# A change to a kernel

A Trainium2 kernel in raw Bass. Each change is traced through the code before it is run; then its result is given, and at the end why.

## The inputs

From the reference program:

~~~python
kernel_name = 'mk_xattn_ffn_d2_seqx_r8_94d4c2'
~~~

The reference program's inputs, by name, type and shape:

~~~text
x: float32 [4, 256, 256]
ctx_2048: float32 [4, 256, 256]
mask_BxSxS2_ff0: float32 [4, 256, 256]
L0_ffn_w_gate_up: float32 [2048, 256]
L0_ffn_w_proj: float32 [256, 1024]
L1_xattn_wq: float32 [256, 256]
L1_xattn_bq: float32 [256]
L1_xattn_wk: float32 [256, 256]
L1_xattn_bk: float32 [256]
L1_xattn_wv: float32 [256, 256]
L1_xattn_bv: float32 [256]
L1_xattn_wo: float32 [256, 256]
L1_xattn_bo: float32 [256]
L1_ffn_ln_w: float32 [256]
L1_ffn_ff_ln_w: float32 [256]
L1_ffn_wq: float32 [256, 2048]
L1_ffn_wk: float32 [256, 512]
L1_ffn_wv: float32 [256, 512]
L1_ffn_wo: float32 [2048, 256]
L1_ffn_wg: float32 [256, 16]
L1_ffn_w1: float32 [16, 256, 256]
L1_ffn_w3: float32 [16, 256, 256]
L1_ffn_w2: float32 [16, 256, 256]
~~~

## The kernel

This version passes the check below. Parts that the changes do not touch are left out, as marked.

~~~python
import concourse.bass as bass
from concourse import mybir
from contextlib import ExitStack
F32 = mybir.dt.float32
F16 = mybir.dt.float16
BF16 = mybir.dt.bfloat16
I32 = mybir.dt.int32
U16 = mybir.dt.uint16
ALU = mybir.AluOpType
ACT = mybir.ActivationFunctionType
AX = mybir.AxisListType
P = 128
B, S, D = 4, 256, 256
TOKENS = B * S
T = TOKENS // P
KB = D // P
TB = S // P
CHUNK = 512
CHUNKS = TOKENS // CHUNK
TC = CHUNK // P
LN_EPS = 1e-5
FP8_MAX = 448.0
FP8_LEAST_NORMAL = 2.0 ** -6
FP8_ROUND = 1.5 * 2.0 ** 20
INT_ROUND = 1.5 * 2.0 ** 23
ACT_EPS, W_EPS = 1e-4, 1e-6
# ... lines 27 to 30 left out
FFN_EPS = 1.1920928955078125e-07
PIECES = 3
SUMS = PIECES * 4
XH, XD = 16, 16
SLOT = 32
XG = XH * SLOT // P
XU = XG * TB
NH, NG, HD = 32, 8, 64
GH = NH // NG
AU = NG * TB
QF = NH * HD
OB = QF // P
NE = 16
TOP_K = 4
WS = 64.0
NEG = -1e30
ARENA = 32768
def build(nc, a, out):
    top = ExitStack()
    with top:
        def sb(name, shape, dt):
            return top.enter_context(nc.sbuf_tensor(name, shape, dt))
        def sem(name):
            return top.enter_context(nc.semaphore(name))
        x = sb("x", [P, T, D], F32)
        xn = sb("xn", [P, T, D], F32)
        work = sb("work", [P, T, D], F32)
# ... lines 58 to 62 left out
        ident = sb("ident", [P, P], F32)
# ... lines 64 to 92 left out
        bk = sb("bk", [P, XG], F32)
        bv = sb("bv", [P, D], F32)
# ... lines 95 to 111 left out
        arena = sb("arena", [P, ARENA], F32)
        def carver(at, end):
            def carve(shape, dt):
                nonlocal at
                size = 1
                for n in shape:
                    size *= n
                words = size * (4 if dt in (F32, I32) else 2) // 4
                assert at + words <= end, (at, words, end)
                v = arena[:, at:at + words]
                at += words
                if dt != F32:
                    v = v.bitcast(dt)
                names = "abcd"[:len(shape)]
                if len(shape) > 1:
                    v = v.rearrange(f"p ({' '.join(names)}) -> p {' '.join(names)}",
                                    **{n: s for n, s in zip(names, shape)})
                return v
            return carve
# ... lines 131 to 147 left out
        wo_hi = carver(18432, 20480)([OB, D], F16)
        wo_lo = carver(9216, 11264)([OB, D], F16)
        ckv = carver(29696, 31744)
        wkv_hi = ckv([2, KB, NG * HD], F16)
        wkv_lo = ckv([2, KB, NG * HD], F16)
        stage = carver(5120, 9216)([2, 2048], F32)
        c1 = carver(0, 5120)
        qy = c1([XG, S], F32)
        ky = c1([XG, S], F32)
        kh = c1([XG, S], F16)
        kl = c1([XG, S], F16)
        qh = c1([XG, S], F16)
        qs = c1([XG, S], F16)
        xv = c1([TB, D], F32)
        mask = c1([TB, S], F32)
        c2 = carver(20480, 29696)
        masked = c2([2, 4, S], F32)
        xp = c2([2, 4, S], F32)
        xpt = c2([2, TB, 4 * P], F32)
        xmax = c2([4, 4], F32)
        xnm = c2([4, 4], F32)
        xsum = c2([4, 4], F32)
        xrec = c2([4, 4], F32)
        c3 = carver(0, 9216)
        o_tok = c3([TB, QF], F32)
        qt = c3([NH, S], F16)
        kat = c3([NG, S], F16)
        c4 = carver(11264, 14336)
        kbt = c4([NG, S], F16)
# ... lines 177 to 204 left out
        ps = top.enter_context(nc.psum_tensor("ps", [P, 8, 512], F32))[:, :, :]
# ... lines 206 to 251 left out
        fw_ready = sem("fw_ready")
        bq4_ready = sem("bq4_ready")
        mask_loaded = sem("mask_loaded")
# ... lines 255 to 258 left out
        xk_y = sem("xk_y")
        xq_h = sem("xq_h")
        xq_ready = sem("xq_ready")
        xk_h = sem("xk_h")
        xk_ready = sem("xk_ready")
        xv_ready = sem("xv_ready")
        x_scores = sem("x_scores")
        x_masked = sem("x_masked")
        x_max = sem("x_max")
        x_exp = sem("x_exp")
        x_pt_trans = sem("x_pt_trans")
        x_pt = sem("x_pt")
        x_o = sem("x_o")
        x_rec = sem("x_rec")
        x_o_read = sem("x_o_read")
        xo_out = sem("xo_out")
        xo_added = sem("xo_added")
        proj = sem("proj")
        rope_parts = sem("rope_parts")
        roped = sem("roped")
        tok_hi = sem("tok_hi")
# ... lines 280 to 314 left out
        FW = 5
        FW_DMAS = [1, 1, 2, 1, 1]
        FW_AT = [2, 4, 6, 9, 11]
        def bank_like(bank, dst):
            if len(dst.shape) == 2:
                return ps[:, bank, :]
            return ps[:, bank, :].rearrange("p (k d) -> p k d", k=KB)
        def heads_bank(bank):
            return ps_h[:, bank, :].rearrange("p (h q) -> p h q", q=P)
        def stage_parts(a, i):
            st = stage[:, i % 2, :]
            if i < 2:
                return [(st, a["wq"].rearrange("(k p) h -> k p h", p=P)[i])]
            if i == 2:
                halves = st.rearrange("p (w k h) -> p w k h", w=2, k=KB)
                return [(halves[:, j, :, :], a[n].rearrange("(k p) h -> p k h", p=P)) for j, n in enumerate(("wk", "wv"))]
            o = (i - 3) * (OB // 2)
            return [(st.rearrange("p (o d) -> p o d", d=D),
                     a["wo"].rearrange("(o p) d -> p o d", p=P)[:, o:o + OB // 2, :])]
        def stage_target(i, hi):
            if i < 2:
                return (wq_hi if hi else wq_lo)[:, i, :]
            if i == 2:
                return (wkv_hi if hi else wkv_lo).rearrange("p w k h -> p (w k h)")
            o = (i - 3) * (OB // 2)
            return (wo_hi if hi else wo_lo)[:, o:o + OB // 2, :].rearrange("p o d -> p (o d)")
        def stage_wait(eng, i):
            eng.wait_ge(stage_loaded[i % 2], 16 * sum(FW_DMAS[i % 2:i + 1:2]))
        def load_expert(sp, a, e, slot):
            for j, name in enumerate(("w1", "w3", "w2")):
                sp.dma_start(e32[slot][:, j, :].rearrange("p (k h) -> p k h", k=KB),
                             a[name].rearrange("e (k p) h -> e p k h", p=P)[e]).then_inc(e_loaded[slot], 16)
        @block.sync
        def _(sp):
# ... lines 349 to 356 left out
            sp.dma_start(below[:, :, :], a["below"].partition_broadcast(P)).then_inc(const_loaded, 16)
            sp.dma_start(bv[:, :], a["bv"].partition_broadcast(P)).then_inc(const_loaded, 16)
            sp.dma_start(bo[:, :], a["bo"].partition_broadcast(P)).then_inc(const_loaded, 16)
            sp.dma_start(ctx32, a["ctx_t"].rearrange("b (k p) n -> p b k n", p=P)).then_inc(ctx_loaded, 16)
# ... lines 361 to 376 left out
            with sp.Fori(0, B) as b:
                sp.wait_ge(x_masked, b * XU)
                sp.dma_start(mask, a["mask"].rearrange("b (t p) l -> b p t l", p=P)[b]).then_inc(mask_loaded, 16)
            sp.wait_ge(x8w_transposed, 3)
# ... lines 381 to 390 left out
        CONSTS = 15 * 16
        @block.gpsimd
        def _(pool):
            steps = 0
            def link(ins):
                nonlocal steps
                steps += 1
                ins.then_inc(pool_step, 1)
                pool.wait_ge(pool_step, steps)
# ... lines 400 to 403 left out
            def root_layernorm(n):
                pool.wait_ge(stats_ready, n + 1)
                link(nc.gpsimd.tensor_scalar(shifted[:, :], meanvar[:, :, 1], LN_EPS, 0.0, ALU.add, ALU.add))
                nc.gpsimd.tensor_tensor(rstd[:, :], shifted[:, :], half_neg[:, :], ALU.pow)\
                    .then_inc(rstd_ready, 1)
# ... lines 409 to 429 left out
            with pool.Fori(0, B) as b:
                pool.wait_ge(x_scores, b * XU)
                for g in range(XG):
                    pool.wait_ge(xk_h, b * XG + g + 1)
                    nc.gpsimd.tensor_tensor(kl[:, g, :], ky[:, g, :], kh[:, g, :], ALU.subtract).then_inc(xk_ready, 1)
            root_layernorm(3)
            def root_rms(n):
                pool.wait_ge(stats_ready, n + 1)
                link(nc.gpsimd.tensor_tensor(shifted[:, :], meanvar[:, :, 0], meanvar[:, :, 0], ALU.mult))
                link(nc.gpsimd.tensor_tensor(shifted[:, :], shifted[:, :], meanvar[:, :, 1], ALU.add))
                link(nc.gpsimd.tensor_scalar(shifted[:, :], shifted[:, :], LN_EPS, 0.0, ALU.add, ALU.add))
                nc.gpsimd.tensor_tensor(rstd[:, :], shifted[:, :], half_neg[:, :], ALU.pow)\
                    .then_inc(rstd_ready, 1)
# ... lines 443 to 464 left out
        def _(act):
            for i in range(PIECES):
                act.wait_ge(w0_loaded[i], 16)
                nc.scalar.activation(w_abs[:, i, :], w32[:, i, :], ACT.Abs).then_inc(w0_cast, 1)
                nc.scalar.activation(w_bf[:, i, :], w32[:, i, :], ACT.Copy).then_inc(w0_cast, 1)
            for i in range(SUMS):
                act.wait_ge(w0_sums, i + 1)
                nc.scalar.activation(w_sc[:, i // 4, (i % 4) * 512:(i % 4) * 512 + 512], ps[:, 4 + i % 4, :],
                                     ACT.Copy, scale=1.0 / 64).then_inc(w0_scale, 1)
            for k in range(KB):
                act.wait_ge(q_transposed, k + 1)
                nc.scalar.activation(q_t[:, k, :], ps_bf[:, k, :], ACT.Copy).then_inc(qt_ready, 1)
            def split_hi(m, scale):
                for c in range(CHUNKS):
                    for k in range(KB):
                        act.wait_ge(blocks_transposed, 4 * m + c * KB + k + 1)
                        nc.scalar.activation(xt_hi[:, k, c * CHUNK:(c + 1) * CHUNK], ps[:, c * KB + k, :],
                                             ACT.Identity, scale=1.0 if scale is None else scale[:, k:k + 1])\
                            .then_inc(xt_hi_ready, 1)
            split_hi(0, None)
            def h0_hi(u):
                act.wait_ge(h0_ready, u + 1)
                nc.scalar.activation(h_hi[:, u % J0, :], h0[:, u % J0, :], ACT.Copy).then_inc(h0_hi_ready, 1)
            for u in range(U0):
                act.wait_ge(gate_up, u + 1)
# ... lines 490 to 505 left out
            for i, (dst, src) in enumerate(((xwk_hi, xwk), (xwv_hi, xwv))):
                nc.scalar.activation(dst[:, :, :], src[:, :, :], ACT.Copy, scale=WS).then_inc(xw_hi_ready, 1)
            for i, dst in enumerate((xwq_hi[:, 0, :], xwq_hi[:, 1, :], xwo_hi[:, :, :])):
                act.wait_ge(x8w_transposed, i + 1)
                nc.scalar.activation(dst, bank_like(4 + i, dst), ACT.Copy, scale=WS).then_inc(xw_hi_ready, 1)
            act.wait_ge(const_loaded, CONSTS)
            nc.scalar.activation(wg_hi[:, :, :], wg[:, :, :], ACT.Copy, scale=WS).then_inc(xw_hi_ready, 1)
            split_hi(1, None)
            act.wait_ge(bq4_ready, 1)
            with act.Fori(0, B) as b:
                act.wait_ge(xq_ready, b * XG)
                act.wait_ge(xk_ready, b * XG)
                act.wait_ge(x_scores, b * XU)
                for g in range(XG):
                    act.wait_ge(xq_proj, b * XG + g // 2 * 2 + 2)
                    nc.scalar.activation(qy[:, g, :], ps[:, g // 2, (g % 2) * S:(g % 2) * S + S], ACT.Identity,
                                         bias=bq4[:, g:g + 1], scale=0.25 / WS).then_inc(xq_y, 1)
                    nc.scalar.activation(qh[:, g, :], ps[:, g // 2, (g % 2) * S:(g % 2) * S + S], ACT.Identity,
                                         bias=bq4[:, g:g + 1], scale=0.25 / WS).then_inc(xq_h, 1)
                for g in range(XG):
                    act.wait_ge(xk_proj, b * XG + g // 2 * 2 + 2)
                    nc.scalar.activation(ky[:, g, :], ps[:, 2 + g // 2, (g % 2) * S:(g % 2) * S + S], ACT.Identity,
                                         bias=bk[:, g:g + 1], scale=1.0 / (WS * WS)).then_inc(xk_y, 1)
                    nc.scalar.activation(kh[:, g, :], ps[:, 2 + g // 2, (g % 2) * S:(g % 2) * S + S], ACT.Identity,
                                         bias=bk[:, g:g + 1], scale=1.0 / (WS * WS)).then_inc(xk_h, 1)
                for u in range(XU):
                    n = b * XU + u
                    act.wait_ge(x_max, n + 1)
                    act.wait_ge(x_pt_trans, n - 1 if u >= 2 else b * XU)
                    for i in range(4):
                        nc.scalar.activation(xp[:, u % 2, i, :], masked[:, u % 2, i, :], ACT.Exp,
                                             bias=xnm[:, u % 4, i:i + 1], accum_out=xsum[:, u % 4, i:i + 1])\
                            .then_inc(x_exp, 1)
            split_hi(2, None)
            split_hi(3, ln_w)
            def token_hi(b, n):
                t, c = n // 6, n % 6
                if c == 5:
                    act.wait_ge(proj, b * 12 + n + 1)
                    nc.scalar.activation(av[:, t, :], ps[:, c, :], ACT.Copy, scale=1.0 / WS).then_inc(v_ready, 1)
                    return
                m = t * 5 + c
                act.wait_ge(roped, b * 10 + m + 1)
                y = yb[:, m % 2, :].rearrange("p (h d) -> p h d", d=HD)
                if c:
                    last = nc.scalar.activation(q2[t][:, c * 8 - 8:c * 8, 0, :], y, ACT.Copy)
                else:
                    last = nc.scalar.activation(ka[t][:, :, :, :], y.unsqueeze(2).broadcast_to([P, NG, 2, HD]), ACT.Copy)
                last.then_inc(tok_hi, 1)
            def turned_tokens(b):
                for n in range(0, 12, 2):
                    t, i = n // 6, n % 6
                    act.wait_ge(tok_transposed, b * 12 + n + 1)
                    dst = qt[:, i * 8 - 16:i * 8 - 8, t * P:(t + 1) * P] if i else kat[:, :, t * P:(t + 1) * P]
                    nc.scalar.activation(dst, heads_bank((6 + n) % 8), ACT.Copy).then_inc(qt_act, 1)
            def attend(b, more):
                def pt_second(u):
                    act.wait_ge(a_pt_trans, b * AU + u + 1)
                    if u >= 2:
                        act.wait_ge(a_o, b * AU + u - 1)
                    nc.scalar.activation(apt[:, u % 2, 1, :], ps[:, 5, :], ACT.Copy).then_inc(a_pt2, 1)
                for u in range(AU):
                    n = b * AU + u
                    L = (u % 2 + 1) * P
# ... lines 570 to 574 left out
                    for i in range(GH):
                        nc.scalar.activation(ap_[:, u % 2, i, 0:L], ps[:, (u % 2) * 2 + i // 2, (i % 2) * S:(i % 2) * S + L],
                                             ACT.Exp, bias=anm[:, u % 4, i:i + 1], scale=1.0 / 8,
                                             accum_out=asum[:, u % 4, i:i + 1]).then_inc(a_exp, 1)
                if more:
                    token_hi(b + 1, 0)
# ... lines 581 to 583 left out
                for n in range(8):
                    t, i = n // 4, n % 4
                    act.wait_ge(ot_transposed, b * 8 + n + 1)
                    nc.scalar.activation(ot_hi[t][:, i * 4:i * 4 + 4, :].rearrange("p o q -> p (o q)"),
                                         ps[:, 4 + n % 4, :], ACT.Copy).then_inc(ot_hi_ready, 1)
                if more:
                    for n in range(2, 12):
# ... lines 591 to 599 left out
            act.wait_ge(logits_shifted, 1)
            nc.scalar.activation(expw, logits, ACT.Exp).then_inc(logits_exp, 1)
            def expert_hi(i, slot):
                act.wait_ge(e_loaded[slot], 48 * (i + 1))
                act.wait_ge(m_out, (4 * i - 2 + 2 * slot) * TC)
                expert_hi_now(slot)
            def expert_hi_now(slot):
                nc.scalar.activation(e_hi[:, slot, :, :, :].rearrange("p w k h -> p (w k h)"),
                                     e32[slot].rearrange("p w h -> p (w h)"), ACT.Copy, scale=WS)\
                    .then_inc(e_hi_ready, 1)
            def act_units(i, last):
                for n in range(4):
                    for h in range(2):
                        act.wait_ge(m_hidden, (4 * i + n) * 2 + h + 1)
                        nc.scalar.activation(sg[:, h, :], ps[:, 2 * h, :], ACT.Silu, scale=1.0 / WS).then_inc(m_silu, 1)
                    for h in range(2):
                        act.wait_ge(m_act, (4 * i + n) * 2 + h + 1)
# ... lines 617 to 622 left out
            def first_second_expert():
                act.wait_ge(e_loaded[1], 48)
                expert_hi_now(1)
# ... lines 626 to 632 left out
        def _(vec):
            steps = 0
            def link(ins):
                nonlocal steps
                steps += 1
                ins.then_inc(vec_step, 1)
                vec.wait_ge(vec_step, steps)
            def statistics(n, src):
                for t in range(T):
                    last = nc.vector.bn_stats(stats[:, t, :], src[:, t, :])
                link(last)
                for t in range(T):
                    last = nc.vector.bn_aggr(meanvar[:, t, :], stats[:, t, :])
                last.then_inc(stats_ready, 1)
            def layernorm(n, signal=None):
                statistics(n, x)
                vec.wait_ge(rstd_ready, n + 1)
                for t in range(T):
                    last = nc.vector.tensor_scalar(xn[:, t, :], x[:, t, :], meanvar[:, t, 0:1], rstd[:, t:t + 1],
                                                   ALU.subtract, ALU.mult)
                if signal is None:
                    link(last)
                else:
                    last.then_inc(signal, 1)
            def rms_scale(n):
                statistics(n, xn)
                vec.wait_ge(rstd_ready, n + 1)
                for t in range(T):
                    last = nc.vector.tensor_scalar(work[:, t, :], xn[:, t, :], rstd[:, t:t + 1], None, ALU.mult)
                last.then_inc(src_ready, 1)
            def q8(src, dst, rows, am, rc, d, signal):
                link(nc.vector.tensor_reduce(am[:, 0:rows], src[:, :, :], AX.X, ALU.max, apply_absolute_value=True))
                link(nc.vector.tensor_scalar(d[:, 0:rows], am[:, 0:rows], 1.0 / 127, Q8_EPS, ALU.mult, ALU.max))
                link(nc.vector.reciprocal(rc[:, 0:rows], d[:, 0:rows]))
                for r in range(rows):
                    last = nc.vector.tensor_scalar(dst[:, r, :], src[:, r, :], rc[:, r:r + 1], 127.0, ALU.mult, ALU.min)
                link(last)
                for r in range(rows):
                    last = nc.vector.tensor_scalar(dst[:, r, :], dst[:, r, :], -127.0, INT_ROUND, ALU.max, ALU.add)
                link(last)
                for r in range(rows):
                    last = nc.vector.tensor_scalar(dst[:, r, :], dst[:, r, :], INT_ROUND, d[:, r:r + 1],
                                                   ALU.subtract, ALU.mult)
                last.then_inc(signal, 1)
            def fp8_round(v, tmp, q):
                return [
                    lambda: nc.vector.tensor_scalar(tmp.bitcast(I32), v.bitcast(I32), 0x7F800000, None,
                                                    ALU.bitwise_and),
                    lambda: nc.vector.tensor_scalar(tmp, tmp, FP8_LEAST_NORMAL, FP8_ROUND, ALU.max, ALU.mult),
                    lambda: nc.vector.tensor_tensor(v, v, tmp, ALU.add),
                    lambda: nc.vector.tensor_tensor(q, v, tmp, ALU.subtract),
                ]
            def fp8_scales(am, rc, d, eps):
                link(nc.vector.tensor_scalar(am[:, :], am[:, :], eps, None, ALU.max))
                link(nc.vector.reciprocal(rc[:, :], am[:, :]))
                nc.vector.tensor_scalar(d[:, :], am[:, :], 1.0 / FP8_MAX, None, ALU.mult)
                link(nc.vector.tensor_scalar(rc[:, :], rc[:, :], FP8_MAX, None, ALU.mult))
# ... lines 690 to 739 left out
            for i in range(PIECES):
# ... lines 741 to 747 left out
                link(nc.vector.tensor_tensor(wa, sc, w, ALU.subtract))
                nc.vector.tensor_tensor(w, w, wa, ALU.add).then_inc(w0_ready, 1)
            def split_lo(m, scale):
                for c in range(CHUNKS):
                    for k in range(KB):
                        vec.wait_ge(xt_hi_ready, 4 * m + c * KB + k + 1)
                        cols = slice(c * CHUNK, (c + 1) * CHUNK)
                        nc.vector.scalar_tensor_tensor(
                            xt_lo[:, k, cols], ps[:, c * KB + k, :],
                            1.0 if scale is None else scale[:, k:k + 1], xt_hi[:, k, cols],
                            ALU.mult, ALU.subtract).then_inc(xt_ready, 1)
            layernorm(1, src_ready)
            split_lo(0, None)
            for u in range(U0):
# ... lines 762 to 767 left out
                if u in FW_AT:
                    i = FW_AT.index(u)
                    vec.wait_ge(fw_hi_ready, i + 1)
                    nc.vector.scalar_tensor_tensor(stage_target(i, False), stage[:, i % 2, :], WS,
                                                   stage_target(i, True), ALU.mult, ALU.subtract).then_inc(fw_ready, 1)
                if u == J0 - 1:
                    vec.wait_ge(xw_loaded, 64)
# ... lines 775 to 797 left out
                nc.vector.scalar_tensor_tensor(lo, bank_like(4 + i, lo), WS, hi, ALU.mult, ALU.subtract)\
                    .then_inc(xw_ready, 1)
            vec.wait_ge(xw_hi_ready, 6)
            nc.vector.scalar_tensor_tensor(wg_lo[:, :, :], wg[:, :, :], WS, wg_hi[:, :, :], ALU.mult, ALU.subtract)\
                .then_inc(xw_ready, 1)
            split_lo(1, None)
            with vec.Fori(0, B) as b:
                vec.wait_ge(x_scores, b * XU)
                for g in range(XG):
                    vec.wait_ge(xq_h, b * XG + g + 1)
                    nc.vector.scalar_tensor_tensor(qs[:, g, :], qh[:, g, :], neg_dup[:, 0:1], qy[:, g, :],
                                                   ALU.mult, ALU.add).then_inc(xq_ready, 1)
                vec.wait_ge(xv_proj, b * TB + TB)
                for k in range(TB):
                    nc.vector.scalar_tensor_tensor(xv[:, k, :], ps[:, 4, k * D:(k + 1) * D], 1.0 / (WS * WS),
                                                   bv[:, :], ALU.mult, ALU.add).then_inc(xv_ready, 1)
                vec.wait_ge(mask_loaded, 16 * b + 16)
                for i in range(XU + 2):
                    if i < XU:
                        n = b * XU + i
                        vec.wait_ge(x_scores, n + 1)
                        vec.wait_ge(x_exp, 4 * n - 4 if i >= 2 else 4 * XU * b)
                        nc.vector.memset(spare[:, :], 0.0)
                        for h in range(4):
                            last = nc.vector.tensor_tensor_reduce(
                                masked[:, i % 2, h, :], ps[:, h, 0:S], mask[:, i % 2, :],
                                1.0, -3.4e38, ALU.add, ALU.max, xmax[:, i % 4, h:h + 1])
                        last.then_inc(x_masked, 1)
                        vec.wait_ge(x_masked, n + 1)
                        nc.vector.tensor_scalar(xnm[:, i % 4, :], xmax[:, i % 4, :], -1.0, None, ALU.mult)\
                            .then_inc(x_max, 1)
                    if 1 <= i <= XU:
                        u = i - 1
                        n = b * XU + u
                        vec.wait_ge(x_pt_trans, n + 1)
                        vec.wait_ge(x_o, n - 1 if u >= 2 else b * XU)
                        nc.vector.tensor_copy(xpt[:, u % 2, :, :], ps[:, 4:6, :]).then_inc(x_pt, 1)
                    if i >= 2:
                        u = i - 2
                        n = b * XU + u
                        g = u // TB
                        nc.vector.reciprocal(xrec[:, u % 4, :], xsum[:, u % 4, :]).then_inc(x_rec, 1)
                        vec.wait_ge(x_rec, n + 1)
                        vec.wait_ge(x_o, n + 1)
                        nc.vector.tensor_tensor(
                            work[:, b * TB + u % TB, g * 64:(g + 1) * 64].rearrange("p (h d) -> p h d", h=4),
                            ps[:, 6 + u % 2, 0:64].rearrange("p (h d) -> p h d", h=4),
                            xrec[:, u % 4, :].unsqueeze(2).broadcast_to([P, 4, XD]), ALU.mult).then_inc(x_o_read, 1)
            vec.wait_ge(x_o_read, B * XU)
            nc.vector.tensor_tensor(x[:, :, :], x[:, :, :], bo[:, :].unsqueeze(1).broadcast_to([P, T, D]), ALU.add)
            q8(work, work, T, amax, recip, dq, src_ready)
            split_lo(2, None)
            for t in range(T):
                vec.wait_ge(xo_out, t + 1)
                nc.vector.scalar_tensor_tensor(x[:, t, :], ps[:, 4 + t % 4, 0:D], 1.0 / WS, x[:, t, :],
                                               ALU.mult, ALU.add).then_inc(xo_added, 1)
            vec.wait_ge(xo_added, T)
            layernorm(3)
            rms_scale(4)
            split_lo(3, ln_w)
            def rope(b, n):
# ... lines 859 to 873 left out
                vec.wait_ge(rope_parts, b * 10 + n + 1)
                nc.vector.tensor_tensor(yb[:, n % 2, :], yb[:, n % 2, :], yr[:, n % 2, :], ALU.add).then_inc(roped, 1)
            def turned_tokens(b):
                for n in range(1, 12, 2):
                    t, i = n // 6, n % 6
                    vec.wait_ge(tok_transposed, b * 12 + n + 1)
                    dst = qt[:, i * 8 - 16:i * 8 - 8, t * P:(t + 1) * P] if i > 1 else kbt[:, :, t * P:(t + 1) * P]
                    nc.vector.tensor_copy(dst, heads_bank((6 + n) % 8)).then_inc(qt_vec, 1)
            def attend(b, more):
                for i in range(AU + 3):
                    if i < AU:
                        n = b * AU + i
                        L = (i % 2 + 1) * P
# ... lines 887 to 901 left out
                    if i >= 3:
                        u = i - 3
                        n = b * AU + u
                        g, t = u // TB, u % TB
                        nc.vector.reciprocal(arec[:, u % 4, :], asum[:, u % 4, :]).then_inc(a_rec, 1)
                        vec.wait_ge(a_rec, n + 1)
                        vec.wait_ge(a_o, n + 1)
                        nc.vector.tensor_tensor(
                            o_tok[:, t, g * GH * HD:(g + 1) * GH * HD].rearrange("p (h d) -> p h d", h=GH),
                            ps[:, 6 + u % 2, 0:GH * HD].rearrange("p (h d) -> p h d", h=GH),
                            arec[:, u % 4, :].unsqueeze(2).broadcast_to([P, GH, HD]), ALU.mult).then_inc(a_o_read, 1)
                    if more and AU <= i < AU + 2:
                        rope(b + 1, i - AU)
# ... lines 915 to 924 left out
                for t in range(TB):
                    vec.wait_ge(wo_out, b * TB + t + 1)
                    nc.vector.scalar_tensor_tensor(xn[:, b * TB + t, :], ps[:, 6 + t, 0:D], 1.0 / WS, xn[:, b * TB + t, :],
                                                   ALU.mult, ALU.add).then_inc(x4_added, 1)
                    if more:
                        for n in range(5 + 2 * t, 7 + 3 * t):
# ... lines 931 to 964 left out
            def expert_lo(i, slot):
                vec.wait_ge(e_hi_ready, 2 * i + slot + 1)
                nc.vector.scalar_tensor_tensor(e_lo[:, slot, :, :, :].rearrange("p w k h -> p (w k h)"),
                                               e32[slot].rearrange("p w h -> p (w h)"), WS,
                                               e_hi[:, slot, :, :, :].rearrange("p w k h -> p (w k h)"),
                                               ALU.mult, ALU.subtract).then_inc(e_ready, 1)
            def add_expert(i, n):
                slot, c = n // 2, n % 2
                for t in range(TC):
                    if t % 2 == 0:
                        vec.wait_ge(m_out, (4 * i + n) * TC + t + 2)
                    xs = x[:, c * TC + t, :]
                    nc.vector.scalar_tensor_tensor(
                        xs, ps[:, 4 + (n % 2) * 2 + t // 2, (t % 2) * D:(t % 2) * D + D],
                        gate[:, c * TC + t, bass.ds(2 * i + slot, 1)], xs, ALU.mult, ALU.add).then_inc(m_added, 1)
# ... lines 980 to 1003 left out
        def _(pe):
# ... lines 1005 to 1007 left out
            for i in range(SUMS):
# ... lines 1009 to 1012 left out
                mm(ps[:, 4 + i % 4, :], group_ones[:, :], w_abs[:, i // 4, (i % 4) * 512:(i % 4) * 512 + 512],
                   start=True, stop=True).then_inc(w0_sums, 1)
            pe.wait_ge(q_rounded, 1)
            for k in range(KB):
# ... lines 1017 to 1030 left out
            def transpose_tokens(m, src):
                pe.wait_ge(src_ready, m + 1)
                for c in range(CHUNKS):
                    for k in range(KB):
                        for t in range(TC):
                            last = nc.tensor.transpose(ps[:, c * KB + k, t * P:(t + 1) * P],
                                                       src[:, c * TC + t, k * P:(k + 1) * P], ident[:, :])
                        last.then_inc(blocks_transposed, 1)
# ... lines 1039 to 1081 left out
            transpose_tokens(1, work)
            def products(dst, pairs):
                n = 0
                for (ah, al), (bh, bl) in pairs:
                    for l, r in ((ah, bh), (ah, bl), (al, bh)):
                        last = mm(dst, l, r, start=(n == 0), stop=(n == 3 * len(pairs) - 1))
                        n += 1
                return last
            pe.wait_ge(xw_ready, 6)
            pe.wait_ge(xt_ready, 8)
            with pe.Fori(0, B) as b:
                pe.wait_ge(x_o_read, b * XU)
                tok = bass.ds(b * S, S)
                for g in range(XG):
                    slots = slice(g * P, (g + 1) * P)
                    products(ps[:, g // 2, (g % 2) * S:(g % 2) * S + S],
                             [((xwq_hi[:, k, slots], xwq_lo[:, k, slots]), (xt_hi[:, k, tok], xt_lo[:, k, tok]))
                              for k in range(KB)]).then_inc(xq_proj, 1)
                for g in range(XG):
                    slots = slice(g * P, (g + 1) * P)
                    products(ps[:, 2 + g // 2, (g % 2) * S:(g % 2) * S + S],
                             [((xwk_hi[:, k, slots], xwk_lo[:, k, slots]), (ct_hi[:, b, k, :], ct_lo[:, b, k, :]))
                              for k in range(KB)]).then_inc(xk_proj, 1)
                for t in range(TB):
                    rows = slice(t * P, (t + 1) * P)
                    products(ps[:, 4, t * D:(t + 1) * D],
                             [((ct_hi[:, b, k, rows], ct_lo[:, b, k, rows]), (xwv_hi[:, k, :], xwv_lo[:, k, :]))
                              for k in range(KB)]).then_inc(xv_proj, 1)
                def scores(u):
                    n, g, t = b * XU + u, u // TB, u % TB
                    if u == 0:
                        pe.wait_ge(xq_h, (b + 1) * XG)
                        pe.wait_ge(xk_h, (b + 1) * XG)
                    if t == 0:
                        pe.wait_ge(xq_ready, b * XG + g + 1)
                        pe.wait_ge(xk_ready, b * XG + g + 1)
                    if u:
                        pe.wait_ge(x_masked, n)
                    for h in range(4):
                        rows = slice(h * SLOT, (h + 1) * SLOT)
                        dst = ps[:, h, 0:S]
                        mm(dst, qs[rows, g, t * P:(t + 1) * P], kh[rows, g, :], start=True, stop=False)
                        last = mm(dst, qs[rows, g, t * P:(t + 1) * P], kl[rows, g, :], start=False, stop=True)
                    last.then_inc(x_scores, 1)
                def turn(u):
                    n = b * XU + u
                    if u == 0:
                        pe.wait_ge(xv_ready, (b + 1) * TB)
                    pe.wait_ge(x_exp, 4 * n + 4)
                    pe.wait_ge(x_pt, n)
                    for k in range(TB):
                        for h in range(4):
                            last = nc.tensor.transpose(ps[:, 4 + k, h * P:(h + 1) * P],
                                                       xp[:, u % 2, h, k * P:(k + 1) * P], ident[:, :])
                    last.then_inc(x_pt_trans, 1)
                def values(u):
                    n, g = b * XU + u, u // TB
                    pe.wait_ge(x_pt, n + 1)
                    if u >= 2:
                        pe.wait_ge(x_o_read, n - 1)
                    for h in range(4):
                        f = (g * 4 + h) * XD
                        for k in range(TB):
                            last = mm(ps[:, 6 + u % 2, h * XD:(h + 1) * XD], xpt[:, u % 2, k, h * P:(h + 1) * P],
                                      xv[:, k, f:f + XD], start=(k == 0), stop=(k == TB - 1))
                    last.then_inc(x_o, 1)
                scores(0)
                for u in range(XU):
                    if u + 1 < XU:
                        scores(u + 1)
                    turn(u)
                    if u:
                        values(u - 1)
                values(XU - 1)
            transpose_tokens(2, work)
            pe.wait_ge(xt_ready, 12)
            for t in range(T):
                rows = slice(t * P, (t + 1) * P)
                if t >= 4:
                    pe.wait_ge(xo_added, t - 3)
# ... lines 1162 to 1199 left out
            def attend(b, more):
                pe.wait_ge(qt_act, b * 6 + 6)
                pe.wait_ge(qt_vec, b * 6 + 6)
                def a_score(u):
                    n, g, t = b * AU + u, u // TB, u % TB
                    L = (t + 1) * P
                    if u >= 2:
                        pe.wait_ge(a_exp, GH * (n - 1))
                    for h in range(GH):
                        q = qt[:, g * GH + h, t * P:(t + 1) * P]
                        bank, at = (u % 2) * 2 + h // 2, (h % 2) * S
                        mm(ps[:, bank, at:at + L], q, kat[:, g, 0:L], start=True, stop=False)
                        mm(ps[:, bank, at + t * P:at + L], ident_bf[:, :], causal[:, :], start=False, stop=False)
                        last = mm(ps[:, bank, at:at + L], q, kbt[:, g, 0:L], start=False, stop=True)
                    last.then_inc(a_scores, 1)
                def a_turn(u):
                    n, t = b * AU + u, u % TB
                    pe.wait_ge(a_exp, GH * n + GH)
                    if u:
                        pe.wait_ge(a_pt, n)
                    if t and u > 1:
                        pe.wait_ge(a_pt2, b * (AU // 2) + u // 2)
                    for k in range(t + 1):
                        for h in range(GH):
                            last = nc.tensor.transpose(ps[:, 4 + k, h * P:(h + 1) * P],
                                                       ap_[:, u % 2, h, k * P:(k + 1) * P], ident[:, :])
                    last.then_inc(a_pt_trans, 1)
                def a_values(u):
                    n, g, t = b * AU + u, u // TB, u % TB
                    pe.wait_ge(a_pt, n + 1)
                    if t:
                        pe.wait_ge(a_pt2, (n + 1) // 2 if isinstance(b, int) else b * (AU // 2) + u // 2 + 1)
                    if u >= 2:
                        pe.wait_ge(a_o_read, n - 1)
                    for h in range(GH):
                        for k in range(t + 1):
                            last = mm(ps[:, 6 + u % 2, h * HD:(h + 1) * HD], apt[:, u % 2, k, h * P:(h + 1) * P],
                                      av[:, k, g * HD:(g + 1) * HD], start=(k == 0), stop=(k == t))
                    last.then_inc(a_o, 1)
# ... lines 1239 to 1302 left out
            def down(i, n, first):
                slot, unit = n // 2, 4 * i + n
                pe.wait_ge(m_split, unit + 1)
                if not first or n >= 2:
                    pe.wait_ge(m_added, (unit - 1) * TC)
                for t in range(TC):
                    rows = slice(t * P, (t + 1) * P)
                    products(ps[:, 4 + (n % 2) * 2 + t // 2, (t % 2) * D:(t % 2) * D + D],
                             [((act_hi[:, n % 2, k, rows], act_lo[:, n % 2, k, rows]),
                               (e_hi[:, slot, 2, k, :], e_lo[:, slot, 2, k, :])) for k in range(KB)]).then_inc(m_out, 1)
            def pe_units(i, first):
                for n in range(4):
                    hidden(i, n, first)
                    if n:
                        down(i, n - 1, first)
                    elif not first:
                        down(i - 1, 3, False)
# ... lines 1320 to 1361 left out
def kernel(**inputs):
# ... lines 1363 to 1368 left out
    aps = {n: nc.dram_tensor(n + "_dram", v.shape, _mybir.dt.from_np(v.dtype), kind="ExternalInput").ap()
           for n, v in arrays.items()}
    out = nc.dram_tensor("out_dram", (TOKENS, D), F32, kind="ExternalOutput").ap()
# ... lines 1372 to 1375 left out
~~~

## The check

Each version is built for the chip and then run in the instruction-level simulator with its race detector on. The run must end, and the outputs must be finite and agree with the reference within bounds. A version can fail by a data race, a semaphore race, a deadlock, NaN or inf, wrong values, a read of memory that it has not written, or a refusal by the build. The simulator fills memory that was never written with NaN and refuses most reads of bytes that still belong to an earlier tile. The race detector takes semaphore waits and drains, with what follows from them, as order. Queue order serves between TensorE's matmuls and transposes, except in the row-tile case below; on another engine it does not order a compute instruction's write after an earlier compute instruction's read, whatever the distance. It also counts as data races, when nothing orders them, two engines on one PSUM bank and 32-partition quadrant, reads included; two matmuls from different row tiles of one tiling mode into one bank and quadrant; and two Pool instructions in which different Q7 cores both read or both write the same 16 partitions, the cores being counted from each operand's start partition. A wait on an engine's compute instruction covers its earlier compute instructions. Most reads of SBUF or PSUM bytes last written under another tensor's name are refused, padding included.

## Change 1, to the kernel above

~~~diff
--- before.py
+++ after.py
@@ -151,14 +151,15 @@
         wkv_hi = ckv([2, KB, NG * HD], F16)
         wkv_lo = ckv([2, KB, NG * HD], F16)
         stage = carver(5120, 9216)([2, 2048], F32)
-        c1 = carver(0, 5120)
+        c1 = carver(0, 9216)
         qy = c1([XG, S], F32)
         ky = c1([XG, S], F32)
         kh = c1([XG, S], F16)
         kl = c1([XG, S], F16)
         qh = c1([XG, S], F16)
         qs = c1([XG, S], F16)
-        xv = c1([TB, D], F32)
+        xv = c1([TB, XH, SLOT], F32)
+        xot = c1([TB, XG, P], F32)
         mask = c1([TB, S], F32)
         c2 = carver(20480, 29696)
         masked = c2([2, 4, S], F32)
@@ -166,8 +167,7 @@
         xpt = c2([2, TB, 4 * P], F32)
         xmax = c2([4, 4], F32)
         xnm = c2([4, 4], F32)
-        xsum = c2([4, 4], F32)
-        xrec = c2([4, 4], F32)
+        xrec = c2([TB, XH], F32)
         c3 = carver(0, 9216)
         o_tok = c3([TB, QF], F32)
         qt = c3([NH, S], F16)
@@ -269,8 +269,11 @@
         x_pt_trans = sem("x_pt_trans")
         x_pt = sem("x_pt")
         x_o = sem("x_o")
+        x_pt2 = sem("x_pt2")
+        x_o_read = sem("x_o_read")
+        x_turned_back = sem("x_turned_back")
         x_rec = sem("x_rec")
-        x_o_read = sem("x_o_read")
+        x_normed = sem("x_normed")
         xo_out = sem("xo_out")
         xo_added = sem("xo_added")
         proj = sem("proj")
@@ -512,30 +515,53 @@
             nc.scalar.activation(wg_hi[:, :, :], wg[:, :, :], ACT.Copy, scale=WS).then_inc(xw_hi_ready, 1)
             split_hi(1, None)
             act.wait_ge(bq4_ready, 1)
-            with act.Fori(0, B) as b:
-                act.wait_ge(xq_ready, b * XG)
-                act.wait_ge(xk_ready, b * XG)
-                act.wait_ge(x_scores, b * XU)
+            def cross_q(b):
                 for g in range(XG):
                     act.wait_ge(xq_proj, b * XG + g // 2 * 2 + 2)
                     nc.scalar.activation(qy[:, g, :], ps[:, g // 2, (g % 2) * S:(g % 2) * S + S], ACT.Identity,
                                          bias=bq4[:, g:g + 1], scale=0.25 / WS).then_inc(xq_y, 1)
                     nc.scalar.activation(qh[:, g, :], ps[:, g // 2, (g % 2) * S:(g % 2) * S + S], ACT.Identity,
                                          bias=bq4[:, g:g + 1], scale=0.25 / WS).then_inc(xq_h, 1)
+            def cross_k(b):
                 for g in range(XG):
                     act.wait_ge(xk_proj, b * XG + g // 2 * 2 + 2)
+                    nc.scalar.activation(kh[:, g, :], ps[:, 2 + g // 2, (g % 2) * S:(g % 2) * S + S], ACT.Identity,
+                                         bias=bk[:, g:g + 1], scale=1.0 / (WS * WS)).then_inc(xk_y, 1)
                     nc.scalar.activation(ky[:, g, :], ps[:, 2 + g // 2, (g % 2) * S:(g % 2) * S + S], ACT.Identity,
-                                         bias=bk[:, g:g + 1], scale=1.0 / (WS * WS)).then_inc(xk_y, 1)
-                    nc.scalar.activation(kh[:, g, :], ps[:, 2 + g // 2, (g % 2) * S:(g % 2) * S + S], ACT.Identity,
                                          bias=bk[:, g:g + 1], scale=1.0 / (WS * WS)).then_inc(xk_h, 1)
-                for u in range(XU):
+            def cross_attend(b, more):
+                def pt_second(u):
                     n = b * XU + u
-                    act.wait_ge(x_max, n + 1)
-                    act.wait_ge(x_pt_trans, n - 1 if u >= 2 else b * XU)
-                    for i in range(4):
-                        nc.scalar.activation(xp[:, u % 2, i, :], masked[:, u % 2, i, :], ACT.Exp,
-                                             bias=xnm[:, u % 4, i:i + 1], accum_out=xsum[:, u % 4, i:i + 1])\
-                            .then_inc(x_exp, 1)
+                    act.wait_ge(x_pt_trans, n + 1)
+                    if u >= 2:
+                        act.wait_ge(x_o, n - 1)
+                    nc.scalar.activation(xpt[:, u % 2, 1, :], ps[:, 5, :], ACT.Copy).then_inc(x_pt2, 1)
+                def output(u):
+                    act.wait_ge(x_o, b * XU + u + 1)
+                    nc.scalar.activation(xot[:, u % TB, u // TB, :], ps[:, 6 + u % 2, 0:P], ACT.Copy)\
+                        .then_inc(x_o_read, 1)
+                for i in range(XU + 4):
+                    if i >= 4:
+                        output(i - 4)
+                    if 2 <= i < XU + 2:
+                        pt_second(i - 2)
+                    if i < XU:
+                        n = b * XU + i
+                        act.wait_ge(x_max, n + 1)
+                        if i >= 2:
+                            act.wait_ge(x_pt_trans, n - 1)
+                        for h in range(4):
+                            nc.scalar.activation(xp[:, i % 2, h, :], masked[:, i % 2, h, :], ACT.Exp,
+                                                 bias=xnm[:, i % 4, h:h + 1]).then_inc(x_exp, 1)
+                    if more and i == XU:
+                        cross_q(b + 1)
+                    if more and i == XU + 1:
+                        cross_k(b + 1)
+            cross_q(0)
+            cross_k(0)
+            with act.Fori(0, B - 1) as b:
+                cross_attend(b, True)
+            cross_attend(B - 1, False)
             split_hi(2, None)
             split_hi(3, ln_w)
             def token_hi(b, n):
@@ -801,22 +827,27 @@
             nc.vector.scalar_tensor_tensor(wg_lo[:, :, :], wg[:, :, :], WS, wg_hi[:, :, :], ALU.mult, ALU.subtract)\
                 .then_inc(xw_ready, 1)
             split_lo(1, None)
-            with vec.Fori(0, B) as b:
-                vec.wait_ge(x_scores, b * XU)
+            nc.vector.memset(xv[:, :, :, XD:SLOT], 1.0).then_inc(x_normed, 1)
+            def cross_q(b):
                 for g in range(XG):
                     vec.wait_ge(xq_h, b * XG + g + 1)
                     nc.vector.scalar_tensor_tensor(qs[:, g, :], qh[:, g, :], neg_dup[:, 0:1], qy[:, g, :],
                                                    ALU.mult, ALU.add).then_inc(xq_ready, 1)
+            def cross_v(b):
                 vec.wait_ge(xv_proj, b * TB + TB)
                 for k in range(TB):
-                    nc.vector.scalar_tensor_tensor(xv[:, k, :], ps[:, 4, k * D:(k + 1) * D], 1.0 / (WS * WS),
-                                                   bv[:, :], ALU.mult, ALU.add).then_inc(xv_ready, 1)
+                    nc.vector.scalar_tensor_tensor(
+                        xv[:, k, :, 0:XD], ps[:, 6, k * D:(k + 1) * D].rearrange("p (h d) -> p h d", d=XD),
+                        1.0 / (WS * WS), bv[:, :].rearrange("p (h d) -> p h d", d=XD), ALU.mult, ALU.add)\
+                        .then_inc(xv_ready, 1)
+            def cross_attend(b, more):
                 vec.wait_ge(mask_loaded, 16 * b + 16)
                 for i in range(XU + 2):
                     if i < XU:
                         n = b * XU + i
+                        if i >= 2:
+                            vec.wait_ge(x_exp, 4 * n - 4)
                         vec.wait_ge(x_scores, n + 1)
-                        vec.wait_ge(x_exp, 4 * n - 4 if i >= 2 else 4 * XU * b)
                         nc.vector.memset(spare[:, :], 0.0)
                         for h in range(4):
                             last = nc.vector.tensor_tensor_reduce(
@@ -826,24 +857,31 @@
                         vec.wait_ge(x_masked, n + 1)
                         nc.vector.tensor_scalar(xnm[:, i % 4, :], xmax[:, i % 4, :], -1.0, None, ALU.mult)\
                             .then_inc(x_max, 1)
-                    if 1 <= i <= XU:
-                        u = i - 1
-                        n = b * XU + u
-                        vec.wait_ge(x_pt_trans, n + 1)
-                        vec.wait_ge(x_o, n - 1 if u >= 2 else b * XU)
-                        nc.vector.tensor_copy(xpt[:, u % 2, :, :], ps[:, 4:6, :]).then_inc(x_pt, 1)
                     if i >= 2:
                         u = i - 2
                         n = b * XU + u
-                        g = u // TB
-                        nc.vector.reciprocal(xrec[:, u % 4, :], xsum[:, u % 4, :]).then_inc(x_rec, 1)
-                        vec.wait_ge(x_rec, n + 1)
-                        vec.wait_ge(x_o, n + 1)
-                        nc.vector.tensor_tensor(
-                            work[:, b * TB + u % TB, g * 64:(g + 1) * 64].rearrange("p (h d) -> p h d", h=4),
-                            ps[:, 6 + u % 2, 0:64].rearrange("p (h d) -> p h d", h=4),
-                            xrec[:, u % 4, :].unsqueeze(2).broadcast_to([P, 4, XD]), ALU.mult).then_inc(x_o_read, 1)
-            vec.wait_ge(x_o_read, B * XU)
+                        vec.wait_ge(x_pt_trans, n + 1)
+                        if u >= 2:
+                            vec.wait_ge(x_o, n - 1)
+                        nc.vector.tensor_copy(xpt[:, u % 2, 0, :], ps[:, 4, :]).then_inc(x_pt, 1)
+                    if more and i == XU:
+                        cross_q(b + 1)
+                if more:
+                    cross_v(b + 1)
+                for t in range(TB):
+                    vec.wait_ge(x_turned_back, b * TB + t + 1)
+                    o = ps[:, 4 + t, :].rearrange("p (h d) -> p h d", d=SLOT)
+                    nc.vector.reciprocal(xrec[:, t, :].unsqueeze(2), o[:, :, XD:XD + 1]).then_inc(x_rec, 1)
+                    vec.wait_ge(x_rec, b * TB + t + 1)
+                    nc.vector.tensor_tensor(work[:, b * TB + t, :].rearrange("p (h d) -> p h d", d=XD), o[:, :, 0:XD],
+                                            xrec[:, t, :].unsqueeze(2).broadcast_to([P, XH, XD]), ALU.mult)\
+                        .then_inc(x_normed, 1)
+            cross_q(0)
+            cross_v(0)
+            with vec.Fori(0, B - 1) as b:
+                cross_attend(b, True)
+            cross_attend(B - 1, False)
+            vec.wait_ge(x_normed, T + 1)
             nc.vector.tensor_tensor(x[:, :, :], x[:, :, :], bo[:, :].unsqueeze(1).broadcast_to([P, T, D]), ALU.add)
             q8(work, work, T, amax, recip, dq, src_ready)
             split_lo(2, None)
@@ -1089,24 +1127,26 @@
                 return last
             pe.wait_ge(xw_ready, 6)
             pe.wait_ge(xt_ready, 8)
-            with pe.Fori(0, B) as b:
-                pe.wait_ge(x_o_read, b * XU)
+            def project_q(b):
                 tok = bass.ds(b * S, S)
                 for g in range(XG):
                     slots = slice(g * P, (g + 1) * P)
                     products(ps[:, g // 2, (g % 2) * S:(g % 2) * S + S],
                              [((xwq_hi[:, k, slots], xwq_lo[:, k, slots]), (xt_hi[:, k, tok], xt_lo[:, k, tok]))
                               for k in range(KB)]).then_inc(xq_proj, 1)
+            def project_k(b):
                 for g in range(XG):
                     slots = slice(g * P, (g + 1) * P)
                     products(ps[:, 2 + g // 2, (g % 2) * S:(g % 2) * S + S],
                              [((xwk_hi[:, k, slots], xwk_lo[:, k, slots]), (ct_hi[:, b, k, :], ct_lo[:, b, k, :]))
                               for k in range(KB)]).then_inc(xk_proj, 1)
+            def project_v(b):
                 for t in range(TB):
                     rows = slice(t * P, (t + 1) * P)
-                    products(ps[:, 4, t * D:(t + 1) * D],
+                    products(ps[:, 6, t * D:(t + 1) * D],
                              [((ct_hi[:, b, k, rows], ct_lo[:, b, k, rows]), (xwv_hi[:, k, :], xwv_lo[:, k, :]))
                               for k in range(KB)]).then_inc(xv_proj, 1)
+            def cross_attend(b, more):
                 def scores(u):
                     n, g, t = b * XU + u, u // TB, u % TB
                     if u == 0:
@@ -1125,10 +1165,12 @@
                     last.then_inc(x_scores, 1)
                 def turn(u):
                     n = b * XU + u
-                    if u == 0:
-                        pe.wait_ge(xv_ready, (b + 1) * TB)
                     pe.wait_ge(x_exp, 4 * n + 4)
-                    pe.wait_ge(x_pt, n)
+                    if u:
+                        pe.wait_ge(x_pt, n)
+                        pe.wait_ge(x_pt2, n)
+                    else:
+                        pe.wait_ge(x_normed, b * TB + 1)
                     for k in range(TB):
                         for h in range(4):
                             last = nc.tensor.transpose(ps[:, 4 + k, h * P:(h + 1) * P],
@@ -1136,23 +1178,42 @@
                     last.then_inc(x_pt_trans, 1)
                 def values(u):
                     n, g = b * XU + u, u // TB
+                    if u == 0:
+                        pe.wait_ge(xv_ready, (b + 1) * TB)
                     pe.wait_ge(x_pt, n + 1)
+                    pe.wait_ge(x_pt2, n + 1)
                     if u >= 2:
                         pe.wait_ge(x_o_read, n - 1)
                     for h in range(4):
-                        f = (g * 4 + h) * XD
                         for k in range(TB):
-                            last = mm(ps[:, 6 + u % 2, h * XD:(h + 1) * XD], xpt[:, u % 2, k, h * P:(h + 1) * P],
-                                      xv[:, k, f:f + XD], start=(k == 0), stop=(k == TB - 1))
+                            last = mm(ps[h * SLOT:(h + 1) * SLOT, 6 + u % 2, 0:P], xv[:, k, g * 4 + h, :],
+                                      xpt[:, u % 2, k, h * P:(h + 1) * P], start=(k == 0), stop=(k == TB - 1))
                     last.then_inc(x_o, 1)
-                scores(0)
-                for u in range(XU):
-                    if u + 1 < XU:
-                        scores(u + 1)
-                    turn(u)
-                    if u:
-                        values(u - 1)
-                values(XU - 1)
+                for i in range(XU + 3):
+                    if i < XU:
+                        scores(i)
+                    if 2 <= i < XU + 2:
+                        turn(i - 2)
+                    if i >= 3:
+                        values(i - 3)
+                    if more and i == XU:
+                        pe.wait_ge(x_masked, (b + 1) * XU)
+                        project_q(b + 1)
+                    if more and i == XU + 1:
+                        project_k(b + 1)
+                pe.wait_ge(x_o_read, (b + 1) * XU)
+                if more:
+                    project_v(b + 1)
+                for t in range(TB):
+                    for g in range(XG):
+                        last = nc.tensor.transpose(ps[:, 4 + t, g * P:(g + 1) * P], xot[:, t, g, :], ident[:, :])
+                    last.then_inc(x_turned_back, 1)
+            project_q(0)
+            project_k(0)
+            project_v(0)
+            with pe.Fori(0, B - 1) as b:
+                cross_attend(b, True)
+            cross_attend(B - 1, False)
             transpose_tokens(2, work)
             pe.wait_ge(xt_ready, 12)
             for t in range(T):
~~~

### Trace

1. The hunks in diff order.
 - `c1` end 5120 to 9216; `xv` to `[TB, XH, SLOT]`; new `xot`; `mask` moves.
 - `xsum` dropped; `xrec` is `[TB, XH]`.
 - New semaphores `x_pt2`, `x_turned_back`, `x_normed`; `x_o_read` declared ahead of `x_rec`.
 - ACT: `cross_q`, `cross_k` (`kh` before `ky`), `cross_attend` with `pt_second` (bank 5) and `output` (banks 6, 7 to `xot`); no `accum_out`.
 - Vector: ones memset, `cross_q`, `cross_v` (bank 6), `xpt` half from bank 4, reciprocal and multiply from banks 4, 5.
 - PE: project functions, V in bank 6; `turn`, `values` into 32-partition slices of banks 6, 7; transposes back into banks 4, 5; batch loop peeled.

2. Constants: XG = 4, XU = 8, TB = 2. `c1` in words: `qy` 0–1024, `ky` 1024–2048, four F16 buffers of 512 up to 4096, `xv` 4096–5120, `xot` 5120–6144, `mask` 6144–6656. The carver's assert holds at 6656 of 9216. Before, `xv` was 4096–4608 and `mask` 4608–5120. So `xot` and `mask` now lie in `stage = carver(5120, 9216)([2, 2048], F32)`, whose slot 0 is 5120–7168. Both share slot 0. Steps 9 and 10 follow this up.

3. Does swapping the `xk_y` and `xk_h` increments break Pool or PE? Pool waits `xk_h` at `b * XG + g + 1` and reads both `ky` and `kh`. `xk_h` now rides on `ky`, issued after `kh`, and a wait on an engine's compute instruction covers its earlier compute instructions. PE's wait on `xk_h` at `(b + 1) * XG` likewise covers both bank reads. Closed.

4. Can projection for b+1 overwrite live data? At i = 8 PE waits `x_masked` at `(b + 1) * XU`, so Vector has read scores 7 in banks 0–3. ACT overwrites `qy`, `qh`, `ky`, `kh` only after `xq_proj` or `xk_proj` of b+1, issued behind all of batch b's scores, which waited on `xq_ready` and `xk_ready`. Vector rewrites `qs` after `xq_h` of b+1; Pool rewrites `kl` after `x_scores` reaches `b * XU`. The removed ACT waits are thus replaced through PE.

5. Turn and values, first trips: PE i = 2 does scores(2) and turn(0), needing `x_exp` 4 and, for b = 0, `x_normed` 1 from the memset. Vector i = 2 copies bank 4, ACT i = 2 copies bank 5: different banks. PE i = 3: turn(1) needs `x_exp` 8, `x_pt` 1, `x_pt2` 1, then values(0). Middle, PE i = 4: scores(4) needs `x_masked` 4, turn(2) `x_exp` 12, values(1) `x_pt` and `x_pt2` 2. ACT i = 4 needs `x_o` 1, `x_pt_trans` 3, `x_max` 5; all come from instructions already issued or not blocked behind ACT i = 4.
 Last: PE i = 8 has turn(6), values(5) with `x_o_read` 4 from ACT i = 7, then project_q. Vector i = 8 copies u = 6 before `cross_q`, so turn(7) gets `x_pt` 7. values(7) needs `x_o_read` 6, from ACT i = 9, whose `cross_k` waits on project_k at PE i = 9. There is no cycle.

6. Bank 6 and the way back: `project_v(b + 1)` follows `x_o_read` at `(b + 1) * XU`, so ACT has read banks 6 and 7. The next values(0) waits `xv_ready` at the new batch's full count, so Vector has read bank 6. The back transposes write banks 4 and 5 after values(7) waited on `x_pt` and `x_pt2`. Vector reads 4+t after `x_turned_back`; turn(0) of b = 1 waits `x_normed` 3 (memset plus two). The final wait is T + 1 = 9, equal to 1 + 8. `xrec` is rewritten only after that chain, and each reciprocal is fenced by `x_rec`.

7. Are the `values` operands and indices right? Output rows `h * SLOT` start at 0, 32, 64, 96; lhsT is `[128, 32]`, rhs `[128, 128]`, both fp32. The Trainium skill's PSUM page makes the zero region bank × written quadrants, so the four `start` flags do not clear each other. Its tensor engine page places column tiles by the output's start partition. Columns 16–31 of each slot hold ones, so they carry the softmax sum; the back transpose puts head g*4+h at column (g*4+h)*32, matching `o[:, :, XD:XD + 1]`. The arithmetic agrees with the removed `accum_out` form.

8. Reused SBUF: `xp` slot u%2 waits `x_pt_trans` n-1; `xpt` halves wait `x_o` n-1; in the next batch both are covered by PE order behind values(7). `masked` slots wait `x_exp`, and across batches `x_turned_back` follows turn(7), which waited on the last exp. `xot` is rewritten after `x_o` of the next batch, issued after the back transposes. The ones memset at 4096–5120 follows `xt_hi_ready`, itself behind PE transposes of the second token set; earlier owners of those words are in lines left out.

9. Is `xot` ordered after `stage`? Its writer waits on `x_o`, PE waited `xw_ready` 6, and Vector issues those increments after its `stage` reads. That covers ACT's `stage` reads through `fw_hi_ready`. Closed.

10. Is `mask` ordered after `stage`? The writer is a DMA from the sync queue: `sp.wait_ge(x_masked, b * XU)`, then `sp.dma_start(mask, ...)`. At b = 0 the wait is for 0 and orders nothing. The sync block is not in the diff, so this prefetch still runs as early as the queue reaches it, but its target is now slot 0 of `stage`. Slot 0 takes pieces i = 0, 2, 4; piece 4 is `wo`'s second half. Vector reads it at u = 11 of the U0 loop through `stage[:, i % 2, :]`. The mask bytes, 1024–1536 inside the slot, are inside that read.

11. What could hold the first mask DMA back? Only a wait in lines 361 to 376, left out. The printed wait after the loop, `sp.wait_ge(x8w_transposed, 3)`, comes later on the same queue, so the mask was not placed behind it. Loading piece 4 itself only has to follow piece 2's use. An order against piece 4's use had no purpose while `mask` sat at 4608–5120. If the sync engine also issued the piece 4 load, queue order would not help: the Trainium skill's DMA page says two DMAs on one engine or queue are not ordered.

12. Later batches: the DMA for b = 1 waits `x_masked` 8, downstream of `xw_ready`, so `stage` is dead. Only the first load is exposed.

13. Weighing: the semaphore counts, banks and operands of the new pipeline close. The open fault is the b = 0 mask load into `stage` slot 0, with a vacuous printed wait, against the load and reads of the last staged weight piece. The forecast is a data race there, ahead of any wrong `wo` values it could cause; an unseen wait in the left-out sync lines is the one thing that would let the version pass.

Verdict before the run: it fails with a data race (chance of passing: 36 in 100).

### Result

The version failed with a data race.

~~~text
RaceCondition: Single-core race (core 0)
WRITE(arena) without proper synchronization with prior op WRITE(arena) that updates stage_loaded0 to 64, but this WRITE only waited on stage_loaded0 >= 48. Both are SDMA packets (numbered per (queue, engine) ring, over the whole run, in the order their producers registered them): prior is packets on HWDGE queue of SP (qSPDynamicHW) engines 0,1,2,3,4,5,6,7,8,9,10,11,12,13,14,15 (#29 on engine 0); current is packets on HWDGE queue of SP (qSPDynamicHW) engines 0,1,2,3,4,5,6,7,8,9,10,11,12,13,14,15 (#30 on engine 0): same ring (engine 0), but no packet from #29 up to (not including) #30 carries DM [cut]
Prior Instruction I-85 :  SP DMACopy wait:S[fw_ready]>=3 out=[dt.float32@arena_set+5120:[[32768, 128], [256, 8], [1, 256]]] in=[dt.float32@wo_dram_set+262144:[[256, 128], [32768, 8], [1, 256]]] queue=qSPDynamicHW mode=Copy oob_is_err=True cce_op=AluOpType.bypass single_packet=False ant_dge_precooked=True  update:S[stage_loaded0]+=16
Current Instruction I-98 :  SP DMACopy out=[dt.float32@arena_set+6144:[[32768, 128], [256, 2], [1, 256]], R64[SP_bcreg0_lo:SP_bcreg0_hi]] in=[dt.float32@mask_dram_set:R[SP_tmp_96][[256, 128], [32768, 2], [1, 256]], R64[SP_bcreg0_lo:SP_bcreg0_hi]] queue=qSPDynamicHW mode=Copy oob_is_err=True cce_op=AluOpType.bypass single_packet=False ant_dge_precooked=True  update:S[mask_loaded]+=16
~~~

## Trying a fix

Step 10 found it. I-98 is the first mask load at arena word 6144; I-85 is the piece 4 load, words 5120 to 7168, raising stage_loaded0 to 64. The repair must order that mask load after the last use of stage, which fw_ready at FW gives.

~~~diff
--- before.py
+++ after.py
@@ -378,4 +378,5 @@
                 for dst, src in stage_parts(a, i):
                     sp.dma_start(dst, src).then_inc(stage_loaded[i % 2], 16)
+            sp.wait_ge(fw_ready, FW)
             with sp.Fori(0, B) as b:
                 sp.wait_ge(x_masked, b * XU)
~~~

Vector raises fw_ready to 5 after reading piece 4, having waited for the cast of it and so for its load; both stage slots are then dead before any mask DMA. The sync queue was already held in this loop for x_masked 8, which comes later, so the new wait should close no cycle. Remaining risk lies in earlier owners, in left-out lines, of words 4096 to 5120, which the ones memset writes. That risk looks small. Chance of passing: 85 in 100.

The patched version passed the check.

The run confirms that `sp.wait_ge(fw_ready, FW)` closes the reported race, and it met no other; the patched version was not run on a chip. It cures the fault: the fifth increment marks piece 4's use. That the wait covers piece 4's load too rests on left-out ACT lines. It gives up the first mask load's overlap with the work before that increment. Giving `mask` words outside `stage` is another place to mend, if their earlier owners allow it.

## Why change 1 failed

The deciding rule is on the Trainium skill's DMA page: the same queue does not order one DMA's write after an earlier DMA's write; only the full completion count shows that the data has landed. Before the change no such order was needed between these two loads, because `mask` stood at 4608–5120, clear of `stage`.

A chip would be harmed too: the mask can corrupt `wo` words before Vector reads them, or be overwritten by them (not run).

The trace in hindsight. Step 10 decided it, on the address sum of step 2 and a first wait for 0. The message bears out both, together with step 11's point that queue order does not help. In step 10 the "mask bytes, 1024–1536" are mislabelled, since those offsets count words.

Step 11 rested on left-out sync lines; its doubt is settled by the message, in which the mask load has no wait that covers piece 4's load. Step 8's earlier owners and step 9's `fw_hi_ready` link also rested on unseen lines. The patched version leaves the new pipeline's counts, banks and operands unchanged and passes, which bears out steps 3 to 7.

To carry over. When a buffer filled by an early DMA moves within a shared arena, recompute its word range and check what order its first load has after every earlier load and read of those words; a first-trip wait for 0 gives none, and a shared DMA queue does not order one load's writes after another's.
